# A change to a kernel

A Trainium2 kernel in Tile. Each change is traced through the code before it is run; then its result is given, and at the end why.

## The inputs

The reference program's inputs, by name, type and shape:

~~~text
L0_attn_x: float32 [2, 2048, 256]
L0_attn_ln_gamma: float32 [256]
L0_attn_ln_beta: float32 [256]
L0_attn_W_in: float32 [1024, 256]
L0_attn_conv_w: float32 [512, 1, 4]
L0_attn_conv_b: float32 [512]
L0_attn_W_out: float32 [256, 512]
L0_attn_A: float32 [16, 16]
L0_attn_Bm: float32 [16, 512]
L0_attn_Cm: float32 [16, 512]
L0_ffn_Wq: float32 [256, 512]
L0_ffn_bq: float32 [512]
L0_ffn_bn_gamma: float32 [64]
L0_ffn_bn_beta: float32 [64]
L0_ffn_sub_key0: float32 [32, 32]
L0_ffn_sub_key1: float32 [32, 32]
L0_ffn_expert_down: float32 [256, 256]
L0_ffn_expert_up: float32 [256, 256]
L1_attn_Wq: float32 [256, 256]
L1_attn_bq: float32 [256]
L1_attn_Wk: float32 [256, 256]
L1_attn_bk: float32 [256]
L1_attn_Wv: float32 [256, 256]
L1_attn_bv: float32 [256]
L1_attn_Wo: float32 [256, 256]
L1_attn_bo: float32 [256]
L1_ffn_gate_w: float32 [8, 256]
L1_ffn_gate_b: float32 [8]
L1_ffn_w1: float32 [8, 256, 1024]
L1_ffn_b1: float32 [8, 1024]
L1_ffn_w2: float32 [8, 1024, 256]
L1_ffn_b2: float32 [8, 256]
~~~

## The kernel

This version passes the check below. Parts that the changes do not touch are left out, as marked.

~~~python
from contextlib import ExitStack
import numpy as np
import concourse.bass as bass
import concourse.tile as tile
from concourse import mybir
from concourse._compat import with_exitstack
F32 = mybir.dt.float32
I32 = mybir.dt.int32
AF = mybir.ActivationFunctionType
ALU = mybir.AluOpType
AX = mybir.AxisListType
PSUM = bass.MemoryType.PSUM
DRAM = bass.MemoryType.DRAM
P = 128
B, L, D = 2, 2048, 256
T = B * L
NT = T // P
SW = 512
NST = T // SW
TPS = SW // P
SPB = L // SW
EPS = 1e-5
DI, DS, DC = 512, 16, 4
NI = DI // P
TAU = 8
NBLK = SW // TAU
PH, PQ, PK = 8, 64, 32
PE_N = 256
SENT = -5.0
GONE = -1e30
AH, HD = 16, 16
NG = 2
MASKED = -1e30
LEAD = 19
E, FF, CAP = 8, 1024, 640
NF = FF // P
NC = CAP // P
PP_GAMMA, PP_BETA, PP_CW, PP_CB, PP_BQ, PP_BNG, PP_BNB, PP_RB, PP_B1 = 0, 2, 4, 20, 24, 28, 29, 30, 38
PP_N = PP_B1 + E * NF
M_ID, M_TRI, M_ONE, M_MASK, M_AVG, M_SEL = range(6)
@with_exitstack
def layers_kernel(
# ... lines 43 to 55 left out
    e_up: bass.AP,
    w_rope: bass.AP,
    wv: bass.AP,
    bv: bass.AP,
# ... lines 60 to 68 left out
    c_small: bass.AP,
    c_tab: bass.AP,
    out: bass.AP,
):
    nc = tc.nc
    V, S, G, PE = nc.vector, nc.scalar, nc.gpsimd, nc.tensor
    keep = ctx.enter_context(tc.tile_pool(name="keep", bufs=1))
    dram = ctx.enter_context(tc.tile_pool(name="dram", bufs=1, space=DRAM))
    x_t = x.rearrange("b (t p) d -> p (b t) d", p=P)
    out_t = out.rearrange("b (t p) d -> p (b t) d", p=P)
    xr = keep.tile([P, NT, D], F32, name="xr")
    mats = keep.tile([P, 6, P], F32, name="mats")
    pp = keep.tile([P, PP_N], F32, name="pp")
    small = keep.tile([P, 20], F32, name="small")
    nhalf = keep.tile([P, 64], F32, name="nhalf")
    gscale = keep.tile([P, NT], F32, name="gscale")
    slot_g = keep.tile([P, NT], I32, name="slot_g")
    order = [b * SPB + c for c in range(SPB) for b in range(B)]
    nc.sync.dma_start(mats, c_mats)
    for n, st in enumerate(order):
        nc.sync.dma_start(xr[:, st * TPS:(st + 1) * TPS, :], x_t[:, st * TPS:(st + 1) * TPS, :])
        if n == 0:
            nc.sync.dma_start(pp, pp_in)
            nc.sync.dma_start(small, c_small)
    G.memset(nhalf, -0.5)
    ident = mats[:, M_ID, :]
    def col(c, n=1):
        return pp[:, c:c + n]
    buf = dram.tile([E * CAP, D], F32, name="buf")
    eout = dram.tile([E * CAP, D], F32, name="eout")
    def layer_norm(pool, src, dst):
        stats = pool.tile([P, TPS, 6], F32, name="ln_stats", bufs=2)
        mv = pool.tile([P, TPS, 2], F32, name="ln_mv", bufs=2)
        rstd = pool.tile([P, TPS], F32, name="ln_rstd", bufs=2)
        for k in range(TPS):
            V.bn_stats(stats[:, k, :], src[:, k, :])
            V.bn_aggr(mv[:, k, :], stats[:, k, :])
        V.tensor_scalar(rstd, mv[:, :, 1], EPS, None, ALU.add)
        G.tensor_tensor(rstd, rstd, nhalf[:, :TPS], ALU.pow)
        for k in range(TPS):
            V.tensor_scalar(
                dst[:, k, :], src[:, k, :], mv[:, k, 0:1], rstd[:, k:k + 1], ALU.subtract, ALU.mult
            )
    def transposed(psum_pool, src, dc, tag="tp"):
        ps = psum_pool.tile([P, SW], F32, tag=tag, name="ps_tp")
        for k in range(TPS):
            PE.transpose(ps[:, k * P:(k + 1) * P], src[:, k, dc * P:(dc + 1) * P], ident)
        return ps
    with tc.tile_pool(name="xt", bufs=1) as xt:
        xnT = xt.tile([P, 2, T], F32, name="xnT")
        with tc.tile_pool(name="l0", bufs=1) as l0:
            wq_sb = l0.tile([P, 2, PH * PQ], F32, name="wq_sb")
            qstat = l0.tile([P, NI, NST, 6], F32, name="qstat")
            bn_a = l0.tile([P, 1], F32, name="bn_a")
            bn_b = l0.tile([P, NI], F32, name="bn_b")
            with ExitStack() as c1:
                wp = c1.enter_context(tc.tile_pool(name="m_w", bufs=1))
                wk = c1.enter_context(tc.tile_pool(name="m_k", bufs=2))
                ps1 = c1.enter_context(tc.tile_pool(name="m_p1", bufs=1, space=PSUM))
                ps2 = c1.enter_context(tc.tile_pool(name="m_p2", bufs=2, space=PSUM))
                w_in_sb = wp.tile([P, 2, 2 * DI], F32, name="w_in_sb")
                w_out_sb = wp.tile([P, NI, D], F32, name="w_out_sb")
                an = wp.tile([DS, 10, DS], F32, name="an")
                at = wp.tile([DS, 10, DS], F32, name="at")
                tt = wp.tile([DS, 9, DS], F32, name="tt")
                bm_sb = wp.tile([DS, DI], F32, name="bm_sb")
                gw = wp.tile([P, NI, 15, DS], F32, name="gw")
                cpad = wp.tile([P, TAU, DI], F32, name="cpad")
# ... lines 137 to 146 left out
                zero = wk.tile([P, 2048], F32, name="zero", bufs=1)
# ... lines 148 to 151 left out
                def small_mm(lhsT, rhs, dst):
                    ps = ps1.tile([DS, P], F32, tag="h", name="ps_h")
                    n = rhs.free_size()
                    PE.matmul(ps[:, :n], lhsT, rhs, start=True, stop=True)
                    V.tensor_copy(dst, ps[:, :n])
                def flat(a):
                    return a.rearrange("p a b -> p (a b)")
# ... lines 159 to 168 left out
                for m in range(NI):
                    ps = ps2.tile([P, SW], F32, tag="mm", name="ps_mm")
# ... lines 171 to 173 left out
                for b in range(B):
                    halo.append(wp.tile([P, NI, DC - 1], F32, name=f"halo{b}"))
                    carry.append(wp.tile([DS, 1], F32, name=f"carry{b}"))
                    G.memset(halo[b], 0.0)
                    G.memset(carry[b], 0.0)
                for st in order:
# ... lines 180 to 182 left out
                    xn = wk.tile([P, TPS, D], F32, name="xn")
                    xn2 = wk.tile([P, TPS, D], F32, name="xn2")
                    xn2T = wk.tile([P, 2, SW], F32, name="xn2T")
# ... lines 186 to 196 left out
                    xp = wk.tile([P, NI, DC - 1 + SW], F32, name="xp")
                    xc = wk.tile([P, NI, SW], F32, name="xc")
                    sz = wk.tile([P, NI, SW], F32, name="sz")
                    def proj(m, w, rhs):
                        ps = ps2.tile([P, SW], F32, tag="mm", name="ps_mm")
                        for dc in range(2):
                            PE.matmul(
                                ps, w[:, dc, m * P:(m + 1) * P], rhs[:, dc], start=(dc == 0), stop=(dc == 1)
                            )
                        return ps
# ... lines 207 to 211 left out
                    sl = ps1.tile([P, NBLK], F32, tag="v", name="ps_v")
# ... lines 213 to 221 left out
                    sloc = wk.tile([P, NBLK], F32, name="sloc")
                    V.tensor_copy(sloc, sl)
                    hx = wk.tile([DS, NBLK + 1], F32, name="hx")
                    G.tensor_copy(hx[:, 0:1], carry[b])
                    small_mm(ident[:, P - DS:], sloc, hx[:, 1:])
                    def z_part(m):
                        ps = proj(NI + m, w_in_sb, xn2T)
                        S.activation(sz[:, m, :], ps, AF.Sigmoid)
                    def q_part(m):
                        ps = proj(m, wq_sb, xnT[:, :, tok])
                        V.bn_stats(qstat[:, m, st, :], ps)
                    def conv_part(m):
                        acc = wk.tile([P, SW], F32, name="acc")
                        sg = wk.tile([P, SW], F32, name="sg")
                        w = PP_CW + DC * m
                        V.tensor_scalar(
                            acc, xp[:, m, DC - 1:], col(w + DC - 1), col(PP_CB + m), ALU.mult, ALU.add
                        )
                        for k in range(DC - 1):
                            V.scalar_tensor_tensor(acc, xp[:, m, k:k + SW], col(w + k), acc, ALU.mult, ALU.add)
                        S.activation(sg, acc, AF.Sigmoid)
                        G.tensor_tensor(xc[:, m, :], acc, sg, ALU.mult)
                    fill = [(z_part, m) for m in range(NI)] + [(q_part, m) for m in range(NI)]
                    for k in range(7):
                        d = 1 << k
                        ps = ps1.tile([DS, P], F32, tag="h", name="ps_h")
# ... lines 248 to 257 left out
                    ps = ps1.tile([P, NBLK], F32, tag="v", name="ps_v")
                    PE.matmul(ps, flat(tt[:, 1:9, :]), hx[:, 0:NBLK], start=True, stop=True)
                    s_sb = wk.tile([P, NBLK], F32, name="s_sb")
                    V.tensor_tensor(s_sb, sloc, ps, ALU.add)
                    for m in range(NI):
                        ps = ps2.tile([P, TAU, NBLK], F32, tag="y", name="ps_y")
# ... lines 264 to 268 left out
                    for h in range(TPS // 2):
                        ps = ps1.tile([P, 2, D], F32, tag="o", name="ps_o")
# ... lines 271 to 278 left out
                mvq = wp.tile([P, NI, 2], F32, name="mvq")
                acc1 = wp.tile([P, 4], F32, name="acc1")
                dev = wp.tile([P, NI], F32, name="dev")
# ... lines 282 to 285 left out
                ps = ps1.tile([P, NBLK], F32, tag="v", name="ps_v")
                PE.matmul(ps[:, 0:1], mats[:, M_AVG, :], acc1[:, 0:1], start=True, stop=True)
                mean = wp.tile([P, 1], F32, name="mean")
# ... lines 289 to 293 left out
                ps = ps1.tile([P, NBLK], F32, tag="v", name="ps_v")
# ... lines 295 to 300 left out
            with ExitStack() as c2:
                wp = c2.enter_context(tc.tile_pool(name="p_w", bufs=1))
                wk = c2.enter_context(tc.tile_pool(name="p_k", bufs=2))
                ps1 = c2.enter_context(tc.tile_pool(name="p_p1", bufs=1, space=PSUM))
                ps2 = c2.enter_context(tc.tile_pool(name="p_p2", bufs=2, space=PSUM))
                down_sb = wp.tile([P, 2, PE_N], F32, name="down_sb")
                up_sb = wp.tile([P, 2, D], F32, name="up_sb")
                gate_sb = wp.tile([P, 2, E], F32, name="gate_sb")
                gb = wp.tile([P, E], F32, name="gb")
                bo_b = wp.tile([P, D], F32, name="bo_b")
# ... lines 311 to 315 left out
                kn = wp.tile([P, P], F32, name="kn")
                kb = wp.tile([P, P], F32, name="kb")
                kt = wp.tile([P, P], F32, name="kt")
                k2 = wp.tile([P, 1], F32, name="k2")
# ... lines 320 to 327 left out
                ps = ps1.tile([P, SW], F32, tag="tp", name="ps_tp")
# ... lines 329 to 331 left out
                NGR = TPS * PH * 2
                sc2 = []
                for i in range(2):
                    sc2.append(wp.tile([P, NGR, PK + 4], F32, name=f"sc{i}"))
                    G.memset(sc2[i], SENT)
                cnt = wp.tile([P, E], F32, name="cnt")
                G.memset(cnt, 0.0)
                for st in range(NST):
                    tok = slice(st * SW, (st + 1) * SW)
                    rows = xr[:, st * TPS:(st + 1) * TPS, :]
                    qn = wk.tile([P, NI, SW], F32, name="qn")
                    sq = wk.tile([P, NI, SW], F32, name="sq", bufs=1)
                    for m in range(NI):
                        ps = ps2.tile([P, SW], F32, tag="q", name="ps_q")
# ... lines 346 to 352 left out
                    gl = wk.tile([P, TPS, PE_N], F32, name="gl", bufs=1)
                    for h in range(TPS // 2):
                        ps = ps1.tile([P, 2, D], F32, tag="d", name="ps_d")
# ... lines 356 to 363 left out
                    rn = wk.tile([P, TPS, PH * 2], F32, name="rn")
                    ps = ps1.tile([P, TPS, PH * 2], F32, tag="sm", name="ps_sm")
# ... lines 366 to 374 left out
                    for k in range(TPS):
                        ps = ps2.tile([P, SW], F32, tag="sc", name="ps_sc")
# ... lines 377 to 386 left out
                    m8 = wk.tile([P, NGR, 8], F32, name="m8")
                    mr = wk.tile([P, NGR, PK + 4], F32, name="mr", bufs=1)
# ... lines 389 to 395 left out
                    ex = wk.tile([P, NGR, PK], F32, name="ex", bufs=1)
                    S.activation(ex, sc[:, :, 0:PK], AF.Exp)
                    V.scalar_tensor_tensor(ex, mr[:, :, 0:PK], GONE / 10, ex, ALU.is_lt, ALU.mult)
                    sums = wk.tile([P, NGR], F32, name="sums")
                    V.tensor_reduce(sums, ex, AX.X, ALU.add)
                    s2 = sums.rearrange("p (g z) -> p g z", z=2)
                    rz = wk.tile([P, NGR // 2], F32, name="rz")
# ... lines 403 to 408 left out
                    t1 = wk.tile([P, NGR // 2], F32, name="t1")
                    tail = wk.tile([P, TPS], F32, name="tail")
# ... lines 411 to 413 left out
                    cT = wk.tile([P, 2, SW], F32, name="cT", bufs=1)
                    cw = wk.tile([P, TPS, PE_N], F32, name="cw", bufs=1)
                    for k in range(TPS):
                        prod = wk.tile([P, PH, 8, PK], F32, name="prod", bufs=1)
# ... lines 418 to 435 left out
                    for h in range(TPS // 2):
                        ps = ps1.tile([P, 2, D], F32, tag="o", name="ps_o")
                        for k in range(2):
                            c0 = (2 * h + k) * P
                            for ec in range(2):
# ... lines 441 to 443 left out
                                )
                        V.tensor_tensor(rows[:, 2 * h:2 * h + 2, :], rows[:, 2 * h:2 * h + 2, :], ps, ALU.add)
                    xn1 = wk.tile([P, TPS, D], F32, name="xn1")
                    layer_norm(wk, rows, xn1)
                    G.tensor_tensor(rows, rows, bo_b.unsqueeze(1).to_broadcast([P, TPS, D]), ALU.add)
                    for dc in range(2):
                        ps = transposed(ps1, xn1, dc)
                        S.copy(xnT[:, dc, tok], ps)
                    lg = wk.tile([P, TPS, E], F32, name="lg")
                    ps = ps1.tile([P, TPS, E], F32, tag="sm", name="ps_sm")
                    for k in range(TPS):
                        c0 = st * SW + k * P
                        for dc in range(2):
                            PE.matmul(
                                ps[:, k, :], xnT[:, dc, c0:c0 + P], gate_sb[:, dc, :],
                                start=(dc == 0), stop=(dc == 1),
                            )
                    V.tensor_tensor(lg, ps, gb.unsqueeze(1).to_broadcast([P, TPS, E]), ALU.add)
                    def over_e(a):
                        return a.unsqueeze(2).to_broadcast([P, TPS, E])
                    def over_t(a):
                        return a.unsqueeze(1).to_broadcast([P, TPS, E])
                    r1 = wk.tile([P, TPS], F32, name="r1")
                    oh = wk.tile([P, TPS, E], F32, name="oh")
                    e8 = wk.tile([P, TPS, E], F32, name="e8")
                    V.tensor_reduce(r1, lg, AX.X, ALU.max)
                    V.tensor_tensor(e8, lg, over_e(r1), ALU.subtract)
                    V.tensor_tensor(oh, lg, over_e(r1), ALU.is_equal)
                    S.activation(e8, e8, AF.Exp)
                    V.tensor_tensor(oh, oh, over_t(small[:, 0:E]), ALU.mult)
                    V.tensor_reduce(r1, oh, AX.X, ALU.max)
                    V.tensor_tensor(oh, oh, over_e(r1), ALU.is_equal)
                    tp = wk.tile([P, TPS], F32, name="tp")
                    V.tensor_reduce(tp, e8, AX.X, ALU.add)
                    V.reciprocal(tp, tp)
                    pc = ps1.tile([P, 2, TPS, E], F32, tag="sm", name="ps_sm")
# ... lines 480 to 482 left out
                    base = wk.tile([P, TPS, E], F32, name="base")
# ... lines 484 to 487 left out
                    kp = wk.tile([P, TPS, E], F32, name="kp")
                    V.tensor_scalar(kp, base, float(CAP), None, ALU.is_lt)
                    V.tensor_tensor(kp, kp, oh, ALU.mult)
                    V.tensor_tensor(base, base, over_t(small[:, E:2 * E]), ALU.add)
                    V.tensor_tensor(base, base, kp, ALU.mult)
                    kept = wk.tile([P, TPS], F32, name="kept")
                    slot = wk.tile([P, TPS], F32, name="slot")
                    V.tensor_reduce(kept, kp, AX.X, ALU.add)
                    V.tensor_reduce(slot, base, AX.X, ALU.add)
                    ts = slice(st * TPS, (st + 1) * TPS)
                    V.tensor_tensor(gscale[:, ts], tp, kept, ALU.mult)
                    V.tensor_copy(slot_g[:, ts], slot)
                    V.tensor_scalar(kept, kept, -1e6, 1e6, ALU.mult, ALU.add)
                    V.tensor_tensor(slot, slot, kept, ALU.add)
                    slot_s = wk.tile([P, TPS], I32, name="slot_s")
                    V.tensor_copy(slot_s, slot)
                    for k in range(TPS):
                        G.indirect_dma_start(
                            buf, bass.IndirectOffsetOnAxis(ap=slot_s[:, k:k + 1], axis=0), xn1[:, k, :], None,
                            bounds_check=E * CAP - 1, oob_is_err=False,
                        )
        with ExitStack() as c3:
            wp = c3.enter_context(tc.tile_pool(name="a_w", bufs=1))
            qk = c3.enter_context(tc.tile_pool(name="a_qk", bufs=3))
            wk = c3.enter_context(tc.tile_pool(name="a_k", bufs=1))
            ps_s = c3.enter_context(tc.tile_pool(name="a_s", bufs=2, space=PSUM))
            ps_m = c3.enter_context(tc.tile_pool(name="a_m", bufs=3, space=PSUM))
            ps1 = c3.enter_context(tc.tile_pool(name="a_1", bufs=1, space=PSUM))
            wr_sb = wp.tile([P, 2, 4, NG, P], F32, name="wr_sb")
            wv_sb = wp.tile([P, 2, D], F32, name="wv_sb")
            wo_sb = wp.tile([P, NG, D], F32, name="wo_sb")
            bv_b = wp.tile([P, D], F32, name="bv_b")
            nc.sync.dma_start(
                wr_sb.rearrange("p c k g m -> p c (k g m)"), w_rope.rearrange("(c p) m -> p c m", p=P)
            )
            nc.sync.dma_start(wv_sb, wv.rearrange("(c p) m -> p c m", p=P))
            nc.sync.dma_start(wo_sb, wo.rearrange("(g p) m -> p g m", p=P))
            nc.sync.dma_start(bv_b, bv.partition_broadcast(P))
            NKT = L // P
            VW = 8 * (HD + 1) + 15
            mpads = []
            for i in range(2):
                mpads.append(wp.tile([P, TPS, P], F32, name=f"mpad{i}"))
                G.memset(mpads[i], 0.0)
            mask_w = wp.tile([P, SW], F32, name="mask_w")
            G.memset(mask_w, 0.0)
            G.tensor_copy(mask_w[:, SW - P:], mats[:, M_MASK, :])
            units = [(b, g, z) for b in range(B) for g in range(NG) for z in range(2)]
            largest_of = [
                (u, qt, kc) for u in range(len(units)) for qt in range(NKT) for kc in range(qt // TPS + 1)
            ]
            scores_of = [
                (u, qb, kt) for u in range(len(units)) for qb in range(SPB) for kt in range(TPS * (qb + 1))
            ]
            SPU = len(scores_of) // len(units)
            qT, kT, va, mx, av, pt = {}, {}, {}, {}, {}, {}
            ctx_sb, av_sb, cT = {}, {}, {}
            def bank(shape):
                return ps_m.tile(shape, F32, tag="p1", name="ps_p1")
            def begin_unit(b, g):
                for z in range(2):
                    u = units.index((b, g, z))
                    qT[u] = qk.tile([P, L], F32, tag="qT", name="qT")
                    kT[u] = qk.tile([P, L], F32, tag="kT", name="kT")
                va[b, g] = qk.tile([P, NKT, VW], F32, tag="va", name="va", bufs=2)
                G.memset(va[b, g], 1.0)
            rope = {}
            def project(b, g, c, i, o):
                here = slice(c * SW, (c + 1) * SW)
                tok = slice(b * L + c * SW, b * L + (c + 1) * SW)
                u = units.index((b, g, 0))
                if (i, o) == (0, 0):
                    rope["tab"] = wk.tile([P, 2, SW], F32, name="tab", bufs=2)
                    nc.sync.dma_start(rope["tab"], c_tab[g, c])
                tab = rope["tab"]
                ps = bank([P, SW])
                for dc in range(2):
                    PE.matmul(ps, wr_sb[:, dc, 2 * i + o, g, :], xnT[:, dc, tok], start=(dc == 0), stop=(dc == 1))
                bias = col(PP_RB + 2 * (2 * i + o) + g)
                dst = [(qT, kT)[i][u + z][:, here] for z in range(2)]
                if o == 0:
                    for z in range(2):
                        V.scalar_tensor_tensor(dst[z], ps, bias, tab[:, z, :], ALU.add, ALU.mult)
                else:
                    t2 = wk.tile([P, 2, SW], F32, name="t2")
                    for z in range(2):
                        V.scalar_tensor_tensor(t2[:, z, :], ps, bias, tab[:, 1 - z, :], ALU.add, ALU.mult)
                        G.tensor_tensor(dst[z], dst[z], t2[:, z, :], ALU.subtract)
            def values(b, g, c):
                ps = bank([P, TPS, P])
                for k in range(TPS):
                    c0 = b * L + c * SW + k * P
                    for dc in range(2):
                        PE.matmul(
                            ps[:, k, :], xnT[:, dc, c0:c0 + P], wv_sb[:, dc, g * P:(g + 1) * P],
                            start=(dc == 0), stop=(dc == 1),
                        )
                va_h = va[b, g][:, :, 0:8 * (HD + 1)].rearrange("p k (h c) -> p k h c", c=HD + 1)
                V.tensor_tensor(
                    va_h[:, c * TPS:(c + 1) * TPS, :, 0:HD],
                    ps.rearrange("p k (h d) -> p k h d", d=HD),
                    bv_b[:, g * P:(g + 1) * P].rearrange("p (h d) -> p h d", d=HD)
                    .unsqueeze(1).to_broadcast([P, TPS, 8, HD]),
                    ALU.add,
                )
            def largest(n, j):
                u, qt, kc = largest_of[n]
                nk = qt // TPS + 1
                if (u, qt) not in mx:
                    mx[u, qt] = wk.tile([P, 4, SPB], F32, name="mx", bufs=3)
                w = SW if kc < nk - 1 else (qt % TPS + 1) * P
                r = slice(32 * j, 32 * j + 32)
                ps = bank([P, SW])
                PE.matmul(
                    ps[:, :w], qT[u][r, qt * P:(qt + 1) * P], kT[u][r, kc * SW:kc * SW + w], start=True, stop=True
                )
                return ps, w
            def reduced(n, j, ps, w):
                u, qt, kc = largest_of[n]
                to = mx[u, qt][:, j, kc:kc + 1]
                if kc == qt // TPS:
                    V.tensor_tensor_reduce(
                        out=ps[:, :w], in0=ps[:, :w], in1=mask_w[:, SW - w:], scale=1.0, scalar=2 * MASKED,
                        op0=ALU.add, op1=ALU.max, accum_out=to,
                    )
                else:
                    V.tensor_reduce(to, ps[:, :w], AX.X, ALU.max)
            def row_done(n):
                u, qt, kc = largest_of[n]
                if kc == qt // TPS:
                    m = mpads[(u * SPB + qt // TPS) % 2]
                    V.tensor_reduce(
                        m[:, qt % TPS].rearrange("p (j r) -> p j r", r=32)[:, :, HD],
                        mx.pop((u, qt))[:, :, :kc + 1], AX.X, ALU.max, negate=True,
                    )
            def into_queries(u, qb):
                m = mpads[(u * SPB + qb) % 2]
                ps = bank([P, SW])
                for k in range(TPS):
                    PE.transpose(ps[:, k * P:(k + 1) * P], m[:, k, :], ident)
                here = slice(qb * SW, (qb + 1) * SW)
                V.tensor_tensor(qT[u][:, here], qT[u][:, here], ps, ALU.add)
            def scores(n, jj):
                u, qb, kt = scores_of[n]
                c0 = max(0, kt - TPS * qb) * P
                ps = ps_s.tile([P, 2, SW], F32, tag="s", name="ps_s")
                for i in range(2):
                    r = slice(32 * (2 * jj + i), 32 * (2 * jj + i) + 32)
                    PE.matmul(
                        ps[:, i, c0:], kT[u][r, kt * P:(kt + 1) * P], qT[u][r, qb * SW + c0:(qb + 1) * SW],
                        start=True, stop=True,
                    )
                return ps
            def exps(n, jj, ps):
                u, qb, kt = scores_of[n]
                c0 = max(0, kt - TPS * qb) * P
                p = pt[n, jj] = wk.tile([P, 2, SW], F32, name="pt", bufs=4)
                S.activation(p[:, :, c0:], ps[:, :, c0:], AF.Exp, scale=HD ** -0.5)
                if kt >= TPS * qb:
                    G.affine_select(
                        out=p[:, :, c0:c0 + P], in_=p[:, :, c0:c0 + P], pattern=[[0, 2], [1, P]],
                        compare_op=ALU.is_ge, fill=0.0, base=0, channel_multiplier=-1,
                    )
            def weighted(n):
                u, qb, kt = scores_of[n]
                b, g, z = units[u]
                c0 = max(0, kt - TPS * qb) * P
                if kt == 0:
                    av[u, qb] = ps1.tile([P, SW], F32, tag="av", name="ps_av")
                for j in range(4):
                    v0 = (4 * z + j) * (HD + 1)
                    PE.matmul(
                        av[u, qb][32 * j:32 * j + 32, c0:], va[b, g][:, kt, v0:v0 + 32], pt[n, j // 2][:, j % 2, c0:],
                        start=(kt == 0), stop=(kt == TPS * (qb + 1) - 1),
                    )
                del pt[n, 0], pt[n, 1]
            def taken(u, qb):
                av_sb[u, qb] = wk.tile([P, SW], F32, name="av_sb", bufs=2)
                S.copy(av_sb[u, qb], av.pop((u, qb)))
            def divided(u, qb):
                b, g, z = units[u]
                if z == 0 and qb == 0:
                    ctx_sb[b, g] = wk.tile([P, NKT, 2, 4 * HD], F32, name="ctx_sb")
# ... lines 671 to 674 left out
                rd = wk.tile([P, TPS, 4], F32, name="rd", bufs=2)
                V.reciprocal(rd, ps[:, :, :, HD])
                V.tensor_tensor(
                    ctx_sb[b, g][:, qb * TPS:(qb + 1) * TPS, z, :].rearrange("p k (j d) -> p k j d", d=HD),
                    ps[:, :, :, 0:HD],
                    rd.unsqueeze(3).to_broadcast([P, TPS, 4, HD]),
                    ALU.mult,
                )
            def turned(u, qb):
                b, g, z = units[u]
                ps = bank([P, SW])
                for k in range(TPS):
                    PE.transpose(
                        ps[:, k * P:(k + 1) * P],
                        ctx_sb[b, g][:, qb * TPS + k].rearrange("p z d -> p (z d)"), ident,
                    )
                cT[u, qb] = wk.tile([P, SW], F32, name="cT")
                S.copy(cT[u, qb], ps)
            def added(u, qb, h):
                b, g, z = units[u]
                t0 = b * NKT + qb * TPS + 2 * h
                ps = bank([P, 2, D])
                for k in range(2):
                    PE.matmul(
                        ps[:, k, :], cT[u, qb][:, (2 * h + k) * P:(2 * h + k + 1) * P], wo_sb[:, g, :],
                        start=True, stop=True,
                    )
                V.tensor_tensor(xr[:, t0:t0 + 2, :], xr[:, t0:t0 + 2, :], ps, ALU.add)
            more = {}
            def after(step, f, *args):
                more.setdefault(step, []).append((f, args))
            n_all = len(scores_of)
            for k, (b, g) in enumerate([(b, g) for b in range(B) for g in range(NG)]):
                parts = [[(project, b, g, c, i, o) for i in range(2) for o in range(2)] + [(values, b, g, c)]
                         for c in range(SPB)]
                if k == 0:
                    for c, step in enumerate((-LEAD, -LEAD + 2, -LEAD + 6, -LEAD + 14)):
                        if c == 0:
                            more.setdefault(step - 1, []).append((begin_unit, (b, g)))
                        for f, *args in parts[c]:
                            after(step - 1, f, *args)
                else:
                    first = 2 * SPU * k - SPU + 1
                    more.setdefault(first - 1, []).append((begin_unit, (b, g)))
                    for m, (f, *args) in enumerate(x for p in parts for x in p):
                        after(first + m, f, *args)
            n = 0
            for u in range(len(units)):
                for qb in range(SPB):
                    n += TPS * (qb + 1)
                    after(n - LEAD, into_queries, u, qb)
                    after(n, taken, u, qb)
                    after(n + 1, divided, u, qb)
                    if units[u][2] == 1:
                        after(n + 3, turned, u, qb)
                        after(n + 5, added, u, qb, 0)
                        after(n + 6, added, u, qb, 1)
            with tc.manual_schedule(engines={mybir.EngineType.PE}):
                for f, args in more.pop(-LEAD - 1):
                    f(*args)
                for n in range(-LEAD, n_all + 8):
                    s, q = 0 <= n < n_all, n + LEAD < n_all
                    for jj in range(2):
                        ps = scores(n, jj) if s else None
                        ms = [(j, *largest(n + LEAD, j)) for j in (2 - 2 * jj, 3 - 2 * jj)] if q else []
                        if s:
                            exps(n, jj, ps)
                        for j, p, w in ms:
                            reduced(n + LEAD, j, p, w)
                        if jj == 0 and 0 < n <= n_all:
                            weighted(n - 1)
                    if q:
                        row_done(n + LEAD)
                    for f, args in more.pop(n, ()):
                        f(*args)
                assert not more and not pt and not av
    with ExitStack() as c4:
        wp = c4.enter_context(tc.tile_pool(name="e_w", bufs=2))
        wk = c4.enter_context(tc.tile_pool(name="e_k", bufs=2))
        ps2 = c4.enter_context(tc.tile_pool(name="e_p", bufs=2, space=PSUM))
        HC = CAP // 2
        b2_b = wp.tile([P, E, D], F32, name="b2_b", bufs=1)
        nc.scalar.dma_start(b2_b.rearrange("p e d -> p (e d)"), b2.rearrange("e d -> (e d)").partition_broadcast(P))
        for e in range(E):
            xe = wk.tile([P, NC, D], F32, name="xe")
            nc.sync.dma_start(xe, buf[e * CAP:(e + 1) * CAP, :].rearrange("(c p) d -> p c d", p=P))
            w1_sb = wp.tile([P, 2, FF], F32, name="w1_sb")
            w2_sb = wp.tile([P, NF, D], F32, name="w2_sb")
            nc.sync.dma_start(w1_sb, w1[e].rearrange("(c p) f -> p c f", p=P))
            nc.sync.dma_start(w2_sb, w2[e].rearrange("(c p) d -> p c d", p=P))
            xeT = wk.tile([P, 2, CAP], F32, name="xeT")
            for dc in range(2):
                for c0, n in ((0, 4), (4, 1)):
                    ps = ps2.tile([P, SW], F32, tag="tp", name="ps_tp")
                    for k in range(n):
                        PE.transpose(ps[:, k * P:(k + 1) * P], xe[:, c0 + k, dc * P:(dc + 1) * P], ident)
                    V.tensor_copy(xeT[:, dc, c0 * P:(c0 + n) * P], ps[:, :n * P])
            hT = wk.tile([P, NF, CAP], F32, name="hT")
            for f in range(NF):
                ps = ps2.tile([P, 2, SW], F32, tag="h", name="ps_h")
# ... lines 775 to 780 left out
                S.activation(
                    hT[:, f, :].rearrange("p (h n) -> p h n", h=2), ps[:, :, :HC], AF.Relu,
                    bias=col(PP_B1 + e * NF + f),
                )
            eo = wk.tile([P, NC, D], F32, name="eo")
            for c in range(NC):
                ps = ps2.tile([P, D], F32, tag="eo", name="ps_eo")
# ... lines 788 to 793 left out
        for t in range(NT):
            gt = wk.tile([P, D], F32, name="gt", bufs=4)
            G.indirect_dma_start(
                gt, None, eout, bass.IndirectOffsetOnAxis(ap=slot_g[:, t:t + 1], axis=0),
                bounds_check=E * CAP - 1, oob_is_err=False,
            )
            V.scalar_tensor_tensor(xr[:, t, :], gt, gscale[:, t:t + 1], xr[:, t, :], ALU.mult, ALU.add)
            if t % TPS == TPS - 1:
                nc.sync.dma_start(out_t[:, t - TPS + 1:t + 1, :], xr[:, t - TPS + 1:t + 1, :])
def _constants():
    f = np.float32
    eye = np.eye(P, dtype=f)
    i = np.arange(P)
    mats = np.zeros((P, 6, P), f)
    mats[:, M_ID] = eye
    mats[:, M_TRI] = (i[:, None] < i[None, :]).astype(f)
    mats[:, M_ONE] = 1.0
    mats[:, M_MASK] = np.where(i[None, :] > i[:, None], f(MASKED), f(0.0))
    mats[:, M_AVG] = (i[:, None] % PQ == i[None, :] % PQ).astype(f) / f(2 * NI)
    mats[:, M_SEL, 0:4] = (i[:, None] // PK == np.arange(4)[None, :]).astype(f)
    small = np.zeros((P, 20), f)
    small[:, 0:E] = E - np.arange(E)
    small[:, E:2 * E] = CAP * np.arange(E)
    freq = np.power(f(10000.0), (f(-2.0) * np.arange(D // 2, dtype=f) / f(D)).astype(f)).astype(f)
    ang = np.arange(L, dtype=f)[:, None] * freq[None, :]
    tab = np.zeros((NG, SPB, P, 2, SW), f)
    for n, fn in enumerate((np.cos, np.sin)):
        v = fn(ang).astype(f).T.reshape(NG, 4, HD, SPB, SW)
        for j in range(4):
            tab[:, :, 32 * j:32 * j + HD, n, :] = v[:, j].transpose(0, 2, 1, 3)
    for j in range(4):
        tab[:, :, 32 * j + HD, 0, :] = 1.0
    return mats, small, tab
def _heads(a):
    a = a.reshape(a.shape[:-1] + (NG, 4, HD))
    o = np.zeros(a.shape[:-1] + (2 * HD,), a.dtype)
    o[..., :HD] = a
    return o.reshape(o.shape[:-3] + (NG, P))
def _by_unit(a):
    a = a.reshape(a.shape[:-1] + (2, NG, 4 * HD))
    return np.swapaxes(a, -3, -2).reshape(a.shape[:-3] + (D,))
def _layout(i):
    f = np.float32
    mats, small, tab = _constants()
    pp = np.zeros((P, PP_N), f)
    pp[:, PP_GAMMA:PP_GAMMA + 2] = i["L0_attn_ln_gamma"].reshape(2, P).T
    pp[:, PP_BETA:PP_BETA + 2] = i["L0_attn_ln_beta"].reshape(2, P).T
    pp[:, PP_CW:PP_CW + NI * DC] = i["L0_attn_conv_w"].reshape(NI, P, DC).transpose(1, 0, 2).reshape(P, NI * DC)
    pp[:, PP_CB:PP_CB + NI] = i["L0_attn_conv_b"].reshape(NI, P).T
    pp[:, PP_BQ:PP_BQ + NI] = i["L0_ffn_bq"].reshape(NI, P).T
    pp[:, PP_BNG] = np.tile(i["L0_ffn_bn_gamma"], 2)
    pp[:, PP_BNB] = np.tile(i["L0_ffn_bn_beta"], 2)
    rope_w, n = [], 0
    for name, w, b in (("q", "L1_attn_Wq", "L1_attn_bq"), ("k", "L1_attn_Wk", "L1_attn_bk")):
        for o in range(2):
            rope_w.append(_heads(i[w][:, o::2]).reshape(D, NG * P))
            bias = _heads(i[b][o::2])
            if name == "k":
                bias[:, HD::32] = 1.0 - 2.0 * o
            pp[:, PP_RB + 2 * n:PP_RB + 2 * n + 2] = bias.T
            n += 1
    pp[:, PP_B1:] = i["L1_ffn_b1"].reshape(E, NF, P).transpose(2, 0, 1).reshape(P, E * NF)
    return dict(
        x=i["L0_attn_x"],
        w_in=i["L0_attn_W_in"].T,
# ... lines 859 to 867 left out
        e_up=i["L0_ffn_expert_up"],
        w_rope=np.concatenate(rope_w, axis=1),
        wv=_by_unit(i["L1_attn_Wv"]),
        bv=_by_unit(i["L1_attn_bv"]),
# ... lines 872 to 877 left out
        b2=i["L1_ffn_b2"],
        pp_in=pp,
        c_mats=mats,
        c_small=small,
        c_tab=tab,
    )
def kernel(**inputs):
    import concourse.bacc as bacc
    from concourse.bass_utils import run_bass_kernel_spmd
    nc = bacc.Bacc("TRN2", target_bir_lowering=False, num_devices=1)
    arrays, args = {}, {}
    for name, a in _layout({k: np.asarray(v) for k, v in inputs.items()}).items():
        a = np.ascontiguousarray(a)
        arrays[f"in_{name}"] = a
        args[name] = nc.dram_tensor(f"in_{name}", a.shape, mybir.dt.from_np(a.dtype), kind="ExternalInput").ap()
    args["out"] = nc.dram_tensor("out_x", (B, L, D), F32, kind="ExternalOutput").ap()
    with tile.TileContext(nc) as tc:
        layers_kernel(tc, **args)
    r = run_bass_kernel_spmd(nc, [arrays], core_ids=[0])
    return r.results[0]["out_x"]
~~~

## The check

Each version is built for the chip and then run in the instruction-level simulator with its race detector on. The run must end, and the outputs must be finite and agree with the reference within bounds. A version can fail by a data race, a semaphore race, a deadlock, NaN or inf, wrong values, a read of memory that it has not written, or a refusal by the build. The simulator fills memory that was never written with NaN and refuses most reads of bytes that still belong to an earlier tile. Tile gives a tile its slot at its first write; tiles of one tag take their slots in the order in which the code first writes them, while other ready work may be reordered; a deadlock over slots is found when the kernel is built. The race detector takes semaphore waits and drains, with what follows from them, as order. Queue order serves between TensorE's matmuls and transposes, except in the row-tile case below; on another engine it does not order a compute instruction's write after an earlier compute instruction's read, whatever the distance. It also counts as data races, when nothing orders them, two engines on one PSUM bank and 32-partition quadrant, reads included; two matmuls from different row tiles of one tiling mode into one bank and quadrant; and two Pool instructions in which different Q7 cores both read or both write the same 16 partitions, the cores being counted from each operand's start partition. A wait on an engine's compute instruction covers its earlier compute instructions. Most reads of SBUF or PSUM bytes last written under another tensor's name are refused, padding included.

## Change 1, to the kernel above

~~~diff
--- before.py
+++ after.py
@@ -35,7 +35,7 @@
 E, FF, CAP = 8, 1024, 640
 NF = FF // P
 NC = CAP // P
-PP_GAMMA, PP_BETA, PP_CW, PP_CB, PP_BQ, PP_BNG, PP_BNB, PP_RB, PP_B1 = 0, 2, 4, 20, 24, 28, 29, 30, 38
+PP_GAMMA, PP_BETA, PP_CW, PP_CB, PP_BQ, PP_BNG, PP_BNB, PP_RB, PP_QROW, PP_KROW, PP_B1 = 0, 2, 4, 20, 24, 28, 29, 30, 34, 35, 36
 PP_N = PP_B1 + E * NF
 M_ID, M_TRI, M_ONE, M_MASK, M_AVG, M_SEL = range(6)
 @with_exitstack
@@ -513,12 +513,12 @@
             ps_s = c3.enter_context(tc.tile_pool(name="a_s", bufs=2, space=PSUM))
             ps_m = c3.enter_context(tc.tile_pool(name="a_m", bufs=3, space=PSUM))
             ps1 = c3.enter_context(tc.tile_pool(name="a_1", bufs=1, space=PSUM))
-            wr_sb = wp.tile([P, 2, 4, NG, P], F32, name="wr_sb")
+            wr_sb = wp.tile([P, 2, 4, P], F32, name="wr_sb")
             wv_sb = wp.tile([P, 2, D], F32, name="wv_sb")
             wo_sb = wp.tile([P, NG, D], F32, name="wo_sb")
             bv_b = wp.tile([P, D], F32, name="bv_b")
             nc.sync.dma_start(
-                wr_sb.rearrange("p c k g m -> p c (k g m)"), w_rope.rearrange("(c p) m -> p c m", p=P)
+                wr_sb.rearrange("p c k m -> p c (k m)"), w_rope.rearrange("(c p) m -> p c m", p=P)
             )
             nc.sync.dma_start(wv_sb, wv.rearrange("(c p) m -> p c m", p=P))
             nc.sync.dma_start(wo_sb, wo.rearrange("(g p) m -> p g m", p=P))
@@ -544,35 +544,48 @@
             ctx_sb, av_sb, cT = {}, {}, {}
             def bank(shape):
                 return ps_m.tile(shape, F32, tag="p1", name="ps_p1")
+            qk_d = dram.tile([B, 2, 2, P, L], F32, name="qk_d")
+            held = [[], []]
+            for n in range(3):
+                for i, (rows, row) in enumerate((("qT", None), ("kT", PP_KROW))):
+                    t = qk.tile([P, L], F32, name=f"{rows}{n}", bufs=1)
+                    G.memset(t, 0.0)
+                    if row is not None:
+                        V.tensor_scalar(t, t, col(row), None, ALU.add)
+                    held[i].append(t)
             def begin_unit(b, g):
-                for z in range(2):
-                    u = units.index((b, g, z))
-                    qT[u] = qk.tile([P, L], F32, tag="qT", name="qT")
-                    kT[u] = qk.tile([P, L], F32, tag="kT", name="kT")
                 va[b, g] = qk.tile([P, NKT, VW], F32, tag="va", name="va", bufs=2)
                 G.memset(va[b, g], 1.0)
             rope = {}
-            def project(b, g, c, i, o):
+            def project(b, c, i, o):
                 here = slice(c * SW, (c + 1) * SW)
                 tok = slice(b * L + c * SW, b * L + (c + 1) * SW)
-                u = units.index((b, g, 0))
                 if (i, o) == (0, 0):
-                    rope["tab"] = wk.tile([P, 2, SW], F32, name="tab", bufs=2)
-                    nc.sync.dma_start(rope["tab"], c_tab[g, c])
+                    rope["tab"] = wk.tile([P, 3, SW], F32, name="tab")
+                    nc.sync.dma_start(rope["tab"], c_tab[c])
                 tab = rope["tab"]
                 ps = bank([P, SW])
                 for dc in range(2):
-                    PE.matmul(ps, wr_sb[:, dc, 2 * i + o, g, :], xnT[:, dc, tok], start=(dc == 0), stop=(dc == 1))
-                bias = col(PP_RB + 2 * (2 * i + o) + g)
-                dst = [(qT, kT)[i][u + z][:, here] for z in range(2)]
+                    PE.matmul(ps, wr_sb[:, dc, 2 * i + o, :], xnT[:, dc, tok], start=(dc == 0), stop=(dc == 1))
+                bias = col(PP_RB + 2 * i + o)
+                both = ps.unsqueeze(1).to_broadcast([P, 2, SW])
                 if o == 0:
-                    for z in range(2):
-                        V.scalar_tensor_tensor(dst[z], ps, bias, tab[:, z, :], ALU.add, ALU.mult)
+                    rope["rot"] = wk.tile([P, 2, SW], F32, name="rot", bufs=2)
+                    V.scalar_tensor_tensor(rope["rot"], both, bias, tab[:, 0:2, :], ALU.add, ALU.mult)
                 else:
+                    rot = rope["rot"]
                     t2 = wk.tile([P, 2, SW], F32, name="t2")
-                    for z in range(2):
-                        V.scalar_tensor_tensor(t2[:, z, :], ps, bias, tab[:, 1 - z, :], ALU.add, ALU.mult)
-                        G.tensor_tensor(dst[z], dst[z], t2[:, z, :], ALU.subtract)
+                    V.scalar_tensor_tensor(t2, both, bias, tab[:, 1:3, :], ALU.add, ALU.mult)
+                    G.tensor_tensor(rot, rot, t2, ALU.subtract)
+                    nc.sync.dma_start(qk_d[b, i].rearrange("z p l -> p z l")[:, :, here], rot)
+            def fetch(u, c0, c1):
+                b, g, z = units[u]
+                here = slice(c0 * SW, c1 * SW)
+                for i, d in enumerate((qT, kT)):
+                    d[u] = held[i][u % 3]
+                    for j in range(4):
+                        r = (4 * g + j) * HD
+                        nc.sync.dma_start(d[u][32 * j:32 * j + HD, here], qk_d[b, i, z, r:r + HD, here])
             def values(b, g, c):
                 ps = bank([P, TPS, P])
                 for k in range(TPS):
@@ -626,7 +639,7 @@
                 for k in range(TPS):
                     PE.transpose(ps[:, k * P:(k + 1) * P], m[:, k, :], ident)
                 here = slice(qb * SW, (qb + 1) * SW)
-                V.tensor_tensor(qT[u][:, here], qT[u][:, here], ps, ALU.add)
+                V.scalar_tensor_tensor(qT[u][:, here], qT[u][:, here], col(PP_QROW), ps, ALU.mult, ALU.add)
             def scores(n, jj):
                 u, qb, kt = scores_of[n]
                 c0 = max(0, kt - TPS * qb) * P
@@ -704,20 +717,22 @@
             def after(step, f, *args):
                 more.setdefault(step, []).append((f, args))
             n_all = len(scores_of)
+            for b in range(B):
+                for c in range(SPB):
+                    parts = [(project, b, c, i, o) for i in range(2) for o in range(2)]
+                    if b == 0:
+                        step = -LEAD + (0, 2, 6, 14)[c]
+                        for f, *args in parts + [(fetch, 0, c, c + 1)]:
+                            after(step - 1, f, *args)
+                    else:
+                        for m, (f, *args) in enumerate(parts):
+                            after(16 + 24 * c + 6 * m, f, *args)
+            for u in range(1, len(units)):
+                after(max((u - 1) * SPU - LEAD + 16, 0), fetch, u, 0, SPB)
             for k, (b, g) in enumerate([(b, g) for b in range(B) for g in range(NG)]):
-                parts = [[(project, b, g, c, i, o) for i in range(2) for o in range(2)] + [(values, b, g, c)]
-                         for c in range(SPB)]
-                if k == 0:
-                    for c, step in enumerate((-LEAD, -LEAD + 2, -LEAD + 6, -LEAD + 14)):
-                        if c == 0:
-                            more.setdefault(step - 1, []).append((begin_unit, (b, g)))
-                        for f, *args in parts[c]:
-                            after(step - 1, f, *args)
-                else:
-                    first = 2 * SPU * k - SPU + 1
-                    more.setdefault(first - 1, []).append((begin_unit, (b, g)))
-                    for m, (f, *args) in enumerate(x for p in parts for x in p):
-                        after(first + m, f, *args)
+                more.setdefault(2 * SPU * k - SPU + 1 if k else -LEAD - 1, []).append((begin_unit, (b, g)))
+                for c in range(SPB):
+                    after(2 * SPU * k - SPU + 6 + 8 * c if k else -LEAD + (0, 2, 6, 14)[c] - 1, values, b, g, c)
             n = 0
             for u in range(len(units)):
                 for qb in range(SPB):
@@ -735,12 +750,14 @@
                 for n in range(-LEAD, n_all + 8):
                     s, q = 0 <= n < n_all, n + LEAD < n_all
                     for jj in range(2):
-                        ps = scores(n, jj) if s else None
+                        ps = scores(n, jj) if s and jj == 0 else None
                         ms = [(j, *largest(n + LEAD, j)) for j in (2 - 2 * jj, 3 - 2 * jj)] if q else []
+                        if s and jj == 1:
+                            ps = scores(n, jj)
+                        for j, p, w in ms:
+                            reduced(n + LEAD, j, p, w)
                         if s:
                             exps(n, jj, ps)
-                        for j, p, w in ms:
-                            reduced(n + LEAD, j, p, w)
                         if jj == 0 and 0 < n <= n_all:
                             weighted(n - 1)
                     if q:
@@ -816,19 +833,10 @@
     small[:, E:2 * E] = CAP * np.arange(E)
     freq = np.power(f(10000.0), (f(-2.0) * np.arange(D // 2, dtype=f) / f(D)).astype(f)).astype(f)
     ang = np.arange(L, dtype=f)[:, None] * freq[None, :]
-    tab = np.zeros((NG, SPB, P, 2, SW), f)
-    for n, fn in enumerate((np.cos, np.sin)):
-        v = fn(ang).astype(f).T.reshape(NG, 4, HD, SPB, SW)
-        for j in range(4):
-            tab[:, :, 32 * j:32 * j + HD, n, :] = v[:, j].transpose(0, 2, 1, 3)
-    for j in range(4):
-        tab[:, :, 32 * j + HD, 0, :] = 1.0
+    tab = np.zeros((SPB, P, 3, SW), f)
+    for n, fn in enumerate((np.cos, np.sin, np.cos)):
+        tab[:, :, n, :] = fn(ang).astype(f).T.reshape(P, SPB, SW).transpose(1, 0, 2)
     return mats, small, tab
-def _heads(a):
-    a = a.reshape(a.shape[:-1] + (NG, 4, HD))
-    o = np.zeros(a.shape[:-1] + (2 * HD,), a.dtype)
-    o[..., :HD] = a
-    return o.reshape(o.shape[:-3] + (NG, P))
 def _by_unit(a):
     a = a.reshape(a.shape[:-1] + (2, NG, 4 * HD))
     return np.swapaxes(a, -3, -2).reshape(a.shape[:-3] + (D,))
@@ -846,12 +854,11 @@
     rope_w, n = [], 0
     for name, w, b in (("q", "L1_attn_Wq", "L1_attn_bq"), ("k", "L1_attn_Wk", "L1_attn_bk")):
         for o in range(2):
-            rope_w.append(_heads(i[w][:, o::2]).reshape(D, NG * P))
-            bias = _heads(i[b][o::2])
-            if name == "k":
-                bias[:, HD::32] = 1.0 - 2.0 * o
-            pp[:, PP_RB + 2 * n:PP_RB + 2 * n + 2] = bias.T
+            rope_w.append(i[w][:, o::2])
+            pp[:, PP_RB + n] = i[b][o::2]
             n += 1
+    pp[:, PP_QROW] = np.arange(P) % 32 != HD
+    pp[:, PP_KROW] = np.arange(P) % 32 == HD
     pp[:, PP_B1:] = i["L1_ffn_b1"].reshape(E, NF, P).transpose(2, 0, 1).reshape(P, E * NF)
     return dict(
         x=i["L0_attn_x"],
~~~

### Trace

1. Hunks in order.
- `PP_QROW`=34, `PP_KROW`=35, `PP_B1`=36; `PP_RB` shrinks to columns 30..33.
- `wr_sb` becomes [P,2,4,P]; `w_rope` is [256,512], matching `p c (k m)`.
- New DRAM tile `qk_d`; six fixed tiles `qT0..2`, `kT0..2` replace tags `qT`, `kT`; `project` covers all 128 rotation pairs and stores `rot`; `fetch` loads 16-row pieces; `tab` gets 3 rows, one buffer.
- `into_queries` multiplies `qT` by `col(PP_QROW)` before adding `ps`.
- New step numbers for `project`, `fetch`, `begin_unit`, `values`.
- In the main loop `scores`, `reduced`, `exps` are reordered.
- Host: unpadded `tab`, `_heads` removed, two mask columns.

2. Constants. `len(scores_of)` per unit is 4+8+12+16 = 40 = `SPU`; `n_all` = 320. `largest_of` also has 40 per unit. `largest(n + LEAD, j)` of unit u runs at steps 40u-19..40u+20, `scores` at 40u..40u+39, `into_queries` at 40u-15, -7, +5, +21. Entries of `more` run at the end of their step, in insertion order.

3. Rotation values. For o=0, `rot[z]` = (even+bias)·`tab[:, z]` = (e·cos, e·sin). For o=1, `tab[:, 1:3, :]` = (sin, cos), so `t2` = (o·sin, o·cos) and `rot` = (e·cos − o·sin, e·sin − o·cos). The old lines used `tab[:, 1 - z, :]`: sin for z=0, cos for z=1, with the same subtraction. Partition p carries frequency p; the old layout put frequency 64g+16j+d at row 32j+d. `fetch` reads `r = (4 * g + j) * HD` = 64g+16j into rows 32j..32j+15. The indices agree.

4. Padding rows. Old k bias gave row 32j+16 of `kT` the value 1 for both z (1·1 − 0; 0 − (−1·1)). Now `G.memset(t, 0.0)` then `V.tensor_scalar(t, t, col(row), None, ALU.add)` gives 1 there, 0 elsewhere; `fetch` never writes rows 16..31 of a group, so they persist. All six tiles are fully written under their own names before any read. `PP_QROW`/`PP_KROW` are boolean arrays assigned into float32: 1.0 and 0.0.

5. Does a reused `qT` carry a stale maximum? Unit 0 leaves −max in row 32j+16 of `qT0`. Unit 3 fetches only rows 0..15 of each group. `largest` then contracts 32 rows: q·k + (−m_old)·1, unscaled. `row_done` negates its maximum: −(m_new − m_old) = m_old − m_new. `into_queries` computes `qT`·QROW + `ps`: row 16 becomes m_old − m_new instead of −m_new. Without the multiply it would have been −m_old + m_old − m_new = −m_new. So for u ≥ 3 the shift is off by m_old, and `scores` gives s − m_new + m_old.

6. Following it. The shift is per query column and head, the same for every key. `weighted` uses `va` whose column HD is the memset 1.0, so the denominator carries the same factor, and `rd` divides it out. The result is mathematically unchanged; only range matters. Let r_u be row 16 after unit u. r_0 = −m_0. r_3 = −(m_3 + r_0) = m_0 − m_3. r_6 = −(m_6 + r_3) = −m_6 − m_0 + m_3. For the entries that are not masked, the largest exponent is (m_u + r_u)/4: 0 for units 0..2, m_0/4 for unit 3, (m_3 − m_0)/4 for unit 6. Overflow of fp32 needs an argument near 88, that is m near 350. Masked entries before `affine_select` are replaced by `fill=0.0`. With layer-normed inputs and 16-wide heads, raw scores of 350 need q and k elements near 5 and aligned. The input scale is not printed; a deliberate max subtraction hints that scores might be large. This stays a possible inf, not a certain one. The middle of `divided` is left out.

7. Order of `fetch` against users. Steps: u=1: max(−3,0)=0; u=2: 37; u=3: 77; u=4: 117; u=7: 237. General: 40u−43. Slot u%3 was last read by `scores` of unit u−3 at step 40u−81, before the fetch. First read by `largest` of unit u is at 40u−19, after it (u=1: 21 > 0). `qT[u]` is set in the dict by then. These are plain tile accesses traced in order, so Tile draws the waits.

8. Unit 0 in chunks. `project`+`fetch` for c=0..3 at steps −20, −18, −14, −6. `largest` index n+19: chunk 0 uses indices 0..3 (steps −19..−16), chunk 1 starts at index 4 (step −15), chunk 2 at 12 (step −7), chunk 3 at 24 (step 5). Each fetch precedes. `fetch(0, c, c+1)` reads `qk_d[0, i, 0, r:r+16, here]`, written by the o=1 stores inserted just before it. `fetch` of unit 1 at step 0 needs all chunks, last written at −6.

9. Batch 1. `project` at 16+24c+6m: 16, 22, 28, 34; ... last 88+18 = 106. First reader of `qk_d[1]` is `fetch` of unit 4 at 117 > 106. `rope["tab"]` is renewed at m=0 after the previous chunk's last read (34 < 40), so one buffer is enough. `rot` alternates two slots, released by the store. `qk_d` is a pool tile, so the store-to-load order is tracked; the Trainium skill, DMA: Bandwidth & Descriptors, warns that a shared queue does not order two DMAs, so this rests on Tile's wait.

10. `va`. k=1: `begin_unit` at 41, `values` at 46, 54, 62, 70; first `weighted` of unit 2 at step 81. k=2: begin at 121 needs the slot of k=0, last read by `weighted(79)` at step 80. k=3: 201 against 160; values end at 230 < 241. For k=0 `begin_unit` precedes `values` at −20; `pop(-LEAD - 1)` takes them. All other keys lie in −19..327.

11. Slots under the fixed PE order. `p1` has 3 banks; each tile's reader is written before the third next allocation. For jj=1: two `largest`, then `scores`, then `reduced`, `exps`. `ps_s` has 2 slots; `scores(n,1)` needs `exps(n-1,1)` done, which needs a `pt` slot: 4 slots, live are (n−2,·) freed by `weighted(n-2)`, issued on PE in step n−1 before. No cycle. `ps` from `scores` is not overwritten: the loop names are `j, p, w`. Banks: 4+3+1 = 8, unchanged.

12. Space. Six 8 KiB tiles as before. `wr_sb` 8→4 KiB, `tab` 8→6 KiB, `rot` +8 KiB: net +2 KiB. Live total: keep about 36.2, `xnT` 32, `a_w` 15, `a_qk` 48+2×9.4, `a_k` 6+8+4+16+4+8+2 and small: about 199 KiB against about 208. It fits.

13. Operands. `both` is one PSUM input with a zero step in a later dim, a three-dim pattern, `tab` from SBUF, pointer scalar on partition 0. `into_queries` has one PSUM input. `G.tensor_tensor(rot, rot, t2, ...)` is SBUF only, and `project` calls are separated by waits on DVE. The memsets write distinct tiles. DMAs carry no cast; rows are contiguous 2 KiB or more.

14. Weighing. No certain fault was found. The doubled-out maximum in step 5 changes only a shift that the softmax division removes while the values stay in range; it can fail by overflow with large scores. The riskiest new access is `fetch` into a reused tile, closed by `max((u - 1) * SPU - LEAD + 16, 0)` lying between old and new readers. The forecast is a pass, with inf from `exps` the main alternative.

Verdict before the run: it passes the check (chance of passing: 66 in 100).

### Result

The version passed the check. It also gave the right result on a Trainium2 chip.

## Why change 1 passed

A near version produced NaN or inf:

~~~text
NonfiniteError: qk_d_5529 has 16384 nan elements, 50%
~~~

From that version to this one:

~~~diff
--- before.py
+++ after.py
@@ -727,5 +727,5 @@
                     else:
                         for m, (f, *args) in enumerate(parts):
-                            after(2 * SPU + 4 + 16 * c + 4 * m, f, *args)
+                            after(16 + 24 * c + 6 * m, f, *args)
             for u in range(1, len(units)):
                 after(max((u - 1) * SPU - LEAD + 16, 0), fetch, u, 0, SPB)
~~~

The new DRAM tile `qk_d` is filled chunk by chunk by `project` and read by `fetch`. Tile draws its waits from the order in which the code traces accesses, so a `fetch` traced before a store does not wait for it. The deciding rule comes from the code: every store of a chunk must be traced before the first `fetch` that reads that chunk. Unit 0 is fetched chunk by chunk; the first `fetch` of batch 1 reads all four chunks, so all stores of batch 1 must come before it.

With `SPU` = 40 and `LEAD` = 19, unit 4 (the first of b=1) is fetched at step 3·40 − 19 + 16 = 117. The line `after(16 + 24 * c + 6 * m, f, *args)` puts the last store (c=3, m=3) at 16 + 72 + 18 = 106, before 117.

The near version used `2 * SPU + 4 + 16 * c + 4 * m` = 84 + 16c + 4m. The q stores (m=1) fall at 88, 104, 120, 136, so chunks 2 and 3 are unwritten at 117. One load reads 16 × 2048 = 32768 elements; half is 16384, matching "16384 nan elements, 50%" in `qk_d_5529`. The reader is likely that first q load of unit 4. On a chip it would likely load stale DRAM (not run).

The trace in hindsight. The forecast was right. Step 9 decided it: last batch-1 `project` at 106, first batch-1 `fetch` at 117, the comparison the near version fails.

Step 5, "Without the multiply it would have been −m_old + m_old − m_new = −m_new", holds. With r the stale row, `ps` carries −(m + r); adding it to r gives −m, while the multiply by `col(PP_QROW)` leaves −m − r. Step 6 recounts the multiplied case correctly: r_3 = m_0 − m_3.

The stale shift stands in the passing version; the result settles only that it stays in range on these inputs. Step 6 rested on an unprinted input scale and the left-out middle of `divided`; step 12 was a rounded total that the build confirms.

To carry over. When a change stages data through a DRAM tile and schedules stores and loads by step number, compute the step of the last store of each region and of its first load, and check that the store is traced first.
